# Splitting the layernorm tile load from its statistics and issuing those loads earlier, in the first and third phases and at the second-to-third hand-over

A Trainium2 kernel in raw Bass, reviewed for correctness before it was run.

## The reference

~~~python
import numpy as np
import jax
import jax.numpy as jnp
def _softmax(x, axis=-1):
    return jax.nn.softmax(x, axis=axis)
def _gelu(x):
    return jax.nn.gelu(x, approximate=True)
def _silu(x):
    return jax.nn.silu(x)
def _sigmoid(x):
    return jax.nn.sigmoid(x)
def _layernorm(x, axis=-1, eps=1e-05):
    m = jnp.mean(x, axis=axis, keepdims=True)
    v = jnp.var(x, axis=axis, keepdims=True)
    return (x - m) / jnp.sqrt(v + eps)
def _scatter_add(tgt, idx, src, axis=0):
    return tgt.at[idx].add(src)
def _segment_sum(src, seg, n):
    return jax.ops.segment_sum(src, seg, n)
kernel_name = 'mk_flamingo_gated_d2_seqx_r4_c6ae40'
def setup_inputs(seed: int=0):
    np.random.seed(seed)
    _w = jnp.asarray
    def _rec_inputs():
        import jax
        import jax.numpy as jnp
        _rk = jax.random.key(seed)
        x = -0.0002928 + 1 * jax.random.normal(jax.random.fold_in(_rk, 1), (16, 128, 512), jnp.float32)
        _lenS = 128 - jax.random.randint(jax.random.fold_in(_rk, 7), (16,), 0, max(1, 128 // 4) + 1, jnp.int32)
        _lenS2 = 128 - jax.random.randint(jax.random.fold_in(_rk, 8), (16,), 0, max(1, 128 // 4) + 1, jnp.int32)
        _ctx_512P = jax.random.normal(jax.random.fold_in(_rk, 11), (16, 16, 128), jnp.float32)
        _ctx_512c = jax.random.dirichlet(jax.random.fold_in(_rk, 511), 0.3 * jnp.ones((16,), jnp.float32), (16, 128))
        _ctx_512t = jnp.einsum('bsk,bkd->bsd', _ctx_512c, _ctx_512P)
        _ctx_512t = _ctx_512t * jax.lax.rsqrt(jnp.mean(jnp.square(_ctx_512t)) + 1e-12) * 0.953939
        ctx_512 = 0.000227908 + 0.99994 * (_ctx_512t + 0.3 * jax.random.normal(jax.random.fold_in(_rk, 611), (16, 128, 128), jnp.float32))
        _g = jax.random.normal(jax.random.fold_in(_rk, 9001), (2, 2), jnp.float32)
        _g = jnp.sign(_g) * jnp.maximum(jnp.abs(_g), 1.0) + (_g == 0) * 1.0
        g_xattn = _g[0]
        g_ffn = _g[1]
        return (x, ctx_512, g_xattn, g_ffn)
    x, ctx_512, g_xattn, g_ffn = _rec_inputs()
    def _L0_xattn_setup():
        import jax, jax.numpy as jnp
        import numpy as np
        B, S, L = (2, 256, 256)
        DIM_Q, H, K, D_C, D_CQ, R = (512, 16, 128, 128, 384, 64)
        def _rope_tables(seq_len, dim, dtype):
            inv_freq = 1.0 / 10000.0 ** (jnp.arange(0, dim, 2, dtype=dtype) / dim)
            t = jnp.arange(seq_len, dtype=dtype)
            freqs = t[:, None] * inv_freq[None, :]
            sin = jnp.repeat(jnp.sin(freqs), 2, axis=-1)
            cos = jnp.repeat(jnp.cos(freqs), 2, axis=-1)
            return (sin, cos)
        def _rotate_half(x):
            h = x.shape[-1] // 2
            return jnp.concatenate([-x[..., h:], x[..., :h]], axis=-1)
        key = jax.random.key(seed)
        ks = jax.random.split(key, 8)
        s_in = 1.0 / np.sqrt(DIM_Q)
        s_k = 1.0 / np.sqrt(K)
        s_cq = 1.0 / np.sqrt(D_CQ)
        s_c = 1.0 / np.sqrt(D_C)
        return {'hidden_q': jax.random.normal(ks[0], (B, S, DIM_Q), jnp.float32), 'kv_c': jax.random.normal(ks[1], (B, L, D_C), jnp.float32), 'Wq': jax.random.normal(ks[2], (H * K, DIM_Q), jnp.float32) * s_in, 'w_kc_q': jax.random.normal(ks[3], (H, K, D_CQ), jnp.float32) * s_k, 'w_kc_kv': jax.random.normal(ks[4], (H, K, D_C), jnp.float32) * s_k, 'W_qr': jax.random.normal(ks[5], (H, D_CQ, R), jnp.float32) * s_cq / np.sqrt(R), 'W_kr': jax.random.normal(ks[6], (H, D_C, R), jnp.float32) * s_c, 'Wo': jax.random.normal(ks[7], (DIM_Q, H * K), jnp.float32) * s_k}
    _L0_xattn_all = _L0_xattn_setup()
    _L0_xattn_in = {k: v for k, v in _L0_xattn_all.items() if k in ('Wq', 'w_kc_q', 'w_kc_kv', 'W_qr', 'W_kr', 'Wo')}
    del _L0_xattn_all
    def _L0_ffn_setup():
        import jax, jax.numpy as jnp
        import numpy as np
        E = 8
        K = 2
        D = 512
        F = 2048
        R = 16
        SCALING = 32.0 / 16.0
        def gelu_new(x):
            return jax.nn.gelu(x, approximate=True)
        key = jax.random.key(seed)
        ks = jax.random.split(key, 9)
        std = 0.02
        hidden_states = jax.random.normal(ks[0], (1, 256, D), dtype=jnp.float32)
        Wr = jax.random.normal(ks[1], (D, E), dtype=jnp.float32) * std
        br = jnp.zeros((E,), dtype=jnp.float32)
        W1 = jax.random.normal(ks[2], (D, F), dtype=jnp.float32) * std
        b1 = jnp.zeros((F,), dtype=jnp.float32)
        W2 = jax.random.normal(ks[3], (F, D), dtype=jnp.float32) * std
        b2 = jnp.zeros((D,), dtype=jnp.float32)
        A1 = jax.random.normal(ks[4], (E, R, D), dtype=jnp.float32) * std
        B1 = jax.random.normal(ks[5], (E, F, R), dtype=jnp.float32) * std
        A2 = jax.random.normal(ks[6], (E, R, F), dtype=jnp.float32) * std
        B2 = jax.random.normal(ks[7], (E, D, R), dtype=jnp.float32) * std
        return {'hidden_states': hidden_states, 'Wr': Wr, 'br': br, 'W1': W1, 'b1': b1, 'W2': W2, 'b2': b2, 'A1': A1, 'B1': B1, 'A2': A2, 'B2': B2}
    _L0_ffn_all = _L0_ffn_setup()
    _L0_ffn_in = {k: v for k, v in _L0_ffn_all.items() if k in ('Wr', 'br', 'W1', 'b1', 'W2', 'b2', 'A1', 'B1', 'A2', 'B2')}
    del _L0_ffn_all
    def _L1_xattn_setup():
        import jax, jax.numpy as jnp
        import numpy as np
        B, S, H, NH, L = (2, 512, 512, 16, 128)
        HD = H // NH
        key = jax.random.key(seed)
        k1, k2, k3, k4, k5 = jax.random.split(key, 5)
        scale = 0.02
        return {'q': jax.random.normal(k1, (B, S, H), dtype=jnp.float32), 'latent_kv': jax.random.normal(k2, (B, S, L), dtype=jnp.float32), 'Wq': jax.random.normal(k3, (H, H), dtype=jnp.float32) * scale, 'Wkv_expand': jax.random.normal(k4, (2 * H, L), dtype=jnp.float32) * scale, 'Wout': jax.random.normal(k5, (H, H), dtype=jnp.float32) * scale}
    _L1_xattn_all = _L1_xattn_setup()
    _L1_xattn_in = {k: v for k, v in _L1_xattn_all.items() if k in ('Wq', 'Wkv_expand', 'Wout')}
    del _L1_xattn_all
    def _L1_ffn_setup():
        import jax, jax.numpy as jnp
        import numpy as np
        B, S, D, K, R = (4, 512, 512, 8, 64)
        key = jax.random.key(seed)
        ks = jax.random.split(key, 7)
        x = jax.random.normal(ks[0], (B, S, D), dtype=jnp.float32)
        U = jax.random.normal(ks[1], (K, D, R), dtype=jnp.float32) * 0.02
        V = jax.random.normal(ks[2], (K, R, D), dtype=jnp.float32) * 0.02
        W1 = jax.random.normal(ks[3], (D, D), dtype=jnp.float32) * 0.02
        b1 = jnp.zeros((D,), dtype=jnp.float32)
        W2 = jax.random.normal(ks[4], (D, K), dtype=jnp.float32) * 0.02
        b2 = jnp.zeros((K,), dtype=jnp.float32)
        return {'x': x, 'U': U, 'V': V, 'W1': W1, 'b1': b1, 'W2': W2, 'b2': b2}
    _L1_ffn_all = _L1_ffn_setup()
    _L1_ffn_in = {k: v for k, v in _L1_ffn_all.items() if k in ('U', 'V', 'W1', 'b1', 'W2', 'b2')}
    del _L1_ffn_all
    return {'x': x, 'ctx_512': ctx_512, 'g_xattn': g_xattn, 'g_ffn': g_ffn, 'L0_xattn_Wq': _L0_xattn_in['Wq'], 'L0_xattn_w_kc_q': _L0_xattn_in['w_kc_q'], 'L0_xattn_w_kc_kv': _L0_xattn_in['w_kc_kv'], 'L0_xattn_W_qr': _L0_xattn_in['W_qr'], 'L0_xattn_W_kr': _L0_xattn_in['W_kr'], 'L0_xattn_Wo': _L0_xattn_in['Wo'], 'L0_ffn_Wr': _L0_ffn_in['Wr'], 'L0_ffn_br': _L0_ffn_in['br'], 'L0_ffn_W1': _L0_ffn_in['W1'], 'L0_ffn_b1': _L0_ffn_in['b1'], 'L0_ffn_W2': _L0_ffn_in['W2'], 'L0_ffn_b2': _L0_ffn_in['b2'], 'L0_ffn_A1': _L0_ffn_in['A1'], 'L0_ffn_B1': _L0_ffn_in['B1'], 'L0_ffn_A2': _L0_ffn_in['A2'], 'L0_ffn_B2': _L0_ffn_in['B2'], 'L1_xattn_Wq': _L1_xattn_in['Wq'], 'L1_xattn_Wkv_expand': _L1_xattn_in['Wkv_expand'], 'L1_xattn_Wout': _L1_xattn_in['Wout'], 'L1_ffn_U': _L1_ffn_in['U'], 'L1_ffn_V': _L1_ffn_in['V'], 'L1_ffn_W1': _L1_ffn_in['W1'], 'L1_ffn_b1': _L1_ffn_in['b1'], 'L1_ffn_W2': _L1_ffn_in['W2'], 'L1_ffn_b2': _L1_ffn_in['b2']}
def reference(x, ctx_512, g_xattn, g_ffn, L0_xattn_Wq, L0_xattn_w_kc_q, L0_xattn_w_kc_kv, L0_xattn_W_qr, L0_xattn_W_kr, L0_xattn_Wo, L0_ffn_Wr, L0_ffn_br, L0_ffn_W1, L0_ffn_b1, L0_ffn_W2, L0_ffn_b2, L0_ffn_A1, L0_ffn_B1, L0_ffn_A2, L0_ffn_B2, L1_xattn_Wq, L1_xattn_Wkv_expand, L1_xattn_Wout, L1_ffn_U, L1_ffn_V, L1_ffn_W1, L1_ffn_b1, L1_ffn_W2, L1_ffn_b2):
    import jax
    import jax.numpy as jnp
    def _L0_xattn_ref(hidden_q, kv_c, Wq, w_kc_q, w_kc_kv, W_qr, W_kr, Wo):
        import jax, jax.numpy as jnp
        import numpy as np
        B, S, L = (2, 256, 256)
        DIM_Q, H, K, D_C, D_CQ, R = (512, 16, 128, 128, 384, 64)
        def _rope_tables(seq_len, dim, dtype):
            inv_freq = 1.0 / 10000.0 ** (jnp.arange(0, dim, 2, dtype=dtype) / dim)
            t = jnp.arange(seq_len, dtype=dtype)
            freqs = t[:, None] * inv_freq[None, :]
            sin = jnp.repeat(jnp.sin(freqs), 2, axis=-1)
            cos = jnp.repeat(jnp.cos(freqs), 2, axis=-1)
            return (sin, cos)
        def _rotate_half(x):
            h = x.shape[-1] // 2
            return jnp.concatenate([-x[..., h:], x[..., :h]], axis=-1)
        b, s, _ = hidden_q.shape
        l = kv_c.shape[1]
        q_hk = (hidden_q @ Wq.T).reshape(b, s, H, K)
        q_big = jnp.einsum('bshk,hkq->bshq', q_hk, w_kc_q)
        sin, cos = _rope_tables(l, D_C, kv_c.dtype)
        kv_rope = kv_c * cos[None] + _rotate_half(kv_c) * sin[None]
        q_r = jnp.einsum('bshq,hqr->bhsr', q_big, W_qr)
        k_r = jnp.einsum('bld,hdr->bhlr', kv_rope, W_kr)
        scores = jnp.einsum('bhsr,bhlr->bhsl', q_r, k_r)
        attn = jax.nn.softmax(scores, axis=-1)
        ctx_c = jnp.einsum('bhsl,bld->bhsd', attn, kv_rope)
        ctx_lat = jnp.einsum('bhsd,hkd->bshk', ctx_c, w_kc_kv)
        out = ctx_lat.reshape(b, s, H * K) @ Wo.T
        return out
    def _L0_ffn_ref(hidden_states, Wr, br, W1, b1, W2, b2, A1, B1, A2, B2):
        import jax, jax.numpy as jnp
        import numpy as np
        E = 8
        K = 2
        D = 512
        F = 2048
        R = 16
        SCALING = 32.0 / 16.0
        def gelu_new(x):
            return jax.nn.gelu(x, approximate=True)
        B, S, Dm = hidden_states.shape
        x = hidden_states.reshape(-1, Dm)
        probs = jax.nn.softmax(x @ Wr + br, axis=-1)
        w, idx = jax.lax.top_k(probs, K)
        combine = jnp.einsum('tk,tke->te', w, jax.nn.one_hot(idx, E, dtype=x.dtype))
        base_h1 = x @ W1 + b1
        t1 = jnp.einsum('td,erd->ter', x, A1)
        l1 = jnp.einsum('ter,efr->tef', t1, B1) * SCALING
        a = gelu_new(base_h1[:, None, :] + l1)
        ca = a * combine[:, :, None]
        mix = ca.sum(axis=1)
        t2 = jnp.einsum('tef,erf->ter', ca, A2)
        l2 = jnp.einsum('ter,edr->td', t2, B2) * SCALING
        out = mix @ W2 + combine.sum(-1, keepdims=True) * b2 + l2
        return out.reshape(B, S, Dm)
    def _L1_xattn_ref(q, latent_kv, Wq, Wkv_expand, Wout):
        import jax, jax.numpy as jnp
        import numpy as np
        B, S, H, NH, L = (2, 512, 512, 16, 128)
        HD = H // NH
        b, sq, _ = q.shape
        sk = latent_kv.shape[1]
        qp = q @ Wq.T
        kv = latent_kv @ Wkv_expand.T
        k, v = jnp.split(kv, 2, axis=-1)
        qh = qp.reshape(b, sq, NH, HD).transpose(0, 2, 1, 3)
        kh = k.reshape(b, sk, NH, HD).transpose(0, 2, 1, 3)
        vh = v.reshape(b, sk, NH, HD).transpose(0, 2, 1, 3)
        inv_sqrt_d = 1.0 / jnp.sqrt(jnp.float32(HD))
        scores = jnp.einsum('bhqd,bhkd->bhqk', qh, kh) * inv_sqrt_d
        causal = jnp.tril(jnp.ones((sq, sk), dtype=bool))
        scores = jnp.where(causal, scores, jnp.finfo(scores.dtype).min)
        attn = jax.nn.softmax(scores, axis=-1)
        out = jnp.einsum('bhqk,bhkd->bhqd', attn, vh)
        out = out.transpose(0, 2, 1, 3).reshape(b, sq, H)
        return out @ Wout.T
    def _L1_ffn_ref(x, U, V, W1, b1, W2, b2):
        import jax, jax.numpy as jnp
        import numpy as np
        B, S, D, K, R = (4, 512, 512, 8, 64)
        h = jax.nn.relu(jnp.einsum('bsd,de->bse', x, W1) + b1)
        alpha = jax.nn.softmax(jnp.einsum('bse,ek->bsk', h, W2) + b2, axis=-1)
        vx = jnp.einsum('krd,bsd->bskr', V, x)
        uvx = jnp.einsum('kdr,bskr->bskd', U, vx)
        out = jnp.einsum('bsk,bskd->bsd', alpha, uvx)
        return out
    x = x + jnp.tanh(g_xattn[0]) * _L0_xattn_ref(_layernorm(x, axis=-1), ctx_512, L0_xattn_Wq, L0_xattn_w_kc_q, L0_xattn_w_kc_kv, L0_xattn_W_qr, L0_xattn_W_kr, L0_xattn_Wo)
    x = x + jnp.tanh(g_ffn[0]) * _L0_ffn_ref(_layernorm(x, axis=-1), L0_ffn_Wr, L0_ffn_br, L0_ffn_W1, L0_ffn_b1, L0_ffn_W2, L0_ffn_b2, L0_ffn_A1, L0_ffn_B1, L0_ffn_A2, L0_ffn_B2)
    x = x + jnp.tanh(g_xattn[1]) * _L1_xattn_ref(_layernorm(x, axis=-1), ctx_512, L1_xattn_Wq, L1_xattn_Wkv_expand, L1_xattn_Wout)
    x = x + jnp.tanh(g_ffn[1]) * _L1_ffn_ref(_layernorm(x, axis=-1), L1_ffn_U, L1_ffn_V, L1_ffn_W1, L1_ffn_b1, L1_ffn_W2, L1_ffn_b2)
    return x
_drawn_inputs = setup_inputs
def setup_inputs(seed=0):
    import zlib
    import numpy as np
    out = dict(_drawn_inputs(seed))
    spreads = {'g_ffn': (-1.0, 0.6),
     'L0_ffn_br': (0.0, 0.8),
     'L0_ffn_b1': (0.0, 0.8),
     'L0_ffn_b2': (0.0, 2.0),
     'L1_ffn_b1': (0.0, 2.0),
     'L1_ffn_b2': (0.0, 2.0)}
    factors = {'L0_ffn_Wr': 6.497,
     'L0_ffn_A1': 8.0,
     'L0_ffn_B1': 8.0,
     'L0_ffn_A2': 8.0,
     'L0_ffn_B2': 8.0,
     'L1_xattn_Wq': 64.0,
     'L1_ffn_U': 4.455,
     'L1_ffn_V': 4.486,
     'L1_ffn_W1': 8.0,
     'L1_ffn_W2': 8.0,
     'L1_xattn_Wkv_expand': 8.0,
     'L1_xattn_Wout': 8.0}
    for name, (base, spread) in spreads.items():
        noise = np.random.default_rng([zlib.crc32(name.encode()), seed]).standard_normal(out[name].shape)
        drawn = base * np.exp(spread * noise) if base else spread * noise
        out[name] = jnp.asarray(drawn.astype(out[name].dtype))
    for name, factor in factors.items():
        out[name] = (out[name] * factor).astype(out[name].dtype)
    return out
~~~

## The kernel before

This version passed the check below.

Parts that the change does not touch are left out, as marked.

~~~python
from contextlib import ExitStack
import numpy as np
import concourse.bass as bass
from concourse import mybir
ALU = mybir.AluOpType
ACT = mybir.ActivationFunctionType
AX = mybir.AxisListType.X
F32 = mybir.dt.float32
FR = mybir.dt.float32r
BF16 = mybir.dt.bfloat16
U32 = mybir.dt.uint32
NT = 2048
D = 512
NM = 4
EPS = 1e-5
NDS = 24
class Op:
    def __init__(self, eng, fn, waits):
        self.eng, self.fn, self.waits = eng, fn, waits
        self.marked = False
        self.sem = self.val = None
class Queue:
# ... lines 23 to 94 left out
def build(nc, i, out):
    ctx = ExitStack()
    with ctx:
        def sem(name):
            return ctx.enter_context(nc.semaphore(name))
        def sb(name, shape, dt, st=None):
            return (st or ctx).enter_context(nc.sbuf_tensor(name, shape, dt))
        PE, DVE, AC, PL = (Queue(sem(n)) for n in ("s_pe", "s_dve", "s_act", "s_pool"))
        SP = DmaQueue([sem(f"s_dma{k}") for k in range(NDS)])
        bank = [Buf(ctx.enter_context(nc.psum_tensor(f"bank{k}", [128, 512], F32))) for k in range(8)]
        AR = sb("AR", [128, 32768], FR)
        XT0 = sb("XT0", [128, 4096], FR)
        STG = sb("STG", [128, 3456], F32)
        XR = sb("XR", [128, 5, 512], F32)
# ... lines 109 to 119 left out
        MSK = sb("MSK", [128, 2, 512], F32)
# ... lines 121 to 124 left out
        MM = sb("MM", [128, 4, 24], F32)
# ... lines 126 to 132 left out
        TM = sb("TM", [128, 4, 512], FR, st12)
        WAB = sb("WAB", [128, 2112], FR, st12)
        SEL = sb("SEL", [128, 4, 128], FR, st12)
        with ExitStack() as st1:
            PT = sb("PT", [128, 2048], FR, st1)
            Pb = sb("Pb", [128, 1024], F32, st1)
            CT = sb("CT", [128, 2048], FR, st1)
# ... lines 140 to 143 left out
            Q = sb("Q", [128, 512], F32, st1)
            K = sb("K", [128, 512], F32, st1)
            kvr = sb("kvr", [128, 4, 128], F32, st1)
        AH = sb("AH", [128, 6144], FR, st12)
        BA = sb("BA", [128, 3, 4, 128], FR, st12)
        WAh, WAl, B2h, B2l = WAB[:, 0:544], WAB[:, 544:1088], WAB[:, 1088:1600], WAB[:, 1600:2112]
        scr = [nc.dram_tensor(f"scr{k}", [NT, D], F32, kind="Internal").ap() for k in range(3)]
        xs = [i["x"], scr[0], scr[1], scr[2], out]
        stored = [[None] * 16 for _ in range(5)]
        xr = Ring([Buf(XR[:, k, :]) for k in range(5)])
        slots = [Buf(STG[:, 512 * k:512 * k + 512]) for k in range(6)]
        def load(dst, src, *waits):
            return SP.do(lambda e: e.dma_start(dst, src), *waits)
        def mm(o, w, x, start, stop, *waits):
            return PE.do(lambda e: e.matmul(o, w, x, start=start, stop=stop, skip_group_check=True), *waits)
        def mm3(o, w, x, start, stop, *waits):
            mm(o, w[1], x[0], start, False, *waits)
            mm(o, w[0], x[1], False, False)
            return mm(o, w[0], x[0], False, stop)
        def tr(o, x, *waits):
            return PE.do(lambda e: e.transpose(o, x, ident[:, :]), *waits)
        def act(o, x, func, *waits, **kw):
            return AC.do(lambda e: e.activation(o, x, func, **kw), *waits)
        def tt(q, o, a, b, op, *waits):
            return q.do(lambda e: e.tensor_tensor(out=o, in0=a, in1=b, op=op), *waits)
        def ts(q, o, a, s1, s2, op0, op1, *waits):
            if op1 is None:
                return q.do(lambda e: e.tensor_scalar(out=o, in0=a, scalar1=s1, scalar2=None, op0=op0), *waits)
            return q.do(lambda e: e.tensor_scalar(out=o, in0=a, scalar1=s1, scalar2=s2, op0=op0, op1=op1), *waits)
        def stt(q, o, a, s, b, op0, op1, *waits):
            return q.do(lambda e: e.scalar_tensor_tensor(out=o, in0=a, scalar=s, in1=b, op0=op0, op1=op1), *waits)
        def copy(q, o, x, *waits):
            if q is AC:
                return act(o, x, ACT.Copy, *waits)
            return q.do(lambda e: e.tensor_copy(o, x), *waits)
        def red(o, x, op, *waits):
            return DVE.do(lambda e: e.tensor_reduce(out=o, in_=x, axis=AX, op=op), *waits)
        def recip(o, x, *waits):
            return DVE.do(lambda e: e.reciprocal(o, x), *waits)
        def split(hq, lq, hi, lo, x, *waits):
            h = copy(hq, hi, x, *waits)
            return tt(lq, lo, x, hi.bitcast(F32), ALU.subtract, h)
        def bc(ap, n):
            return ap.unsqueeze(2).to_broadcast([128, ap.shape[1], n])
        def wsplit(slot, src, n, hi, lo, *free, hq=None, rearr=None):
            raw = slot.ap[:, 0:n]
            ld = load(raw, src, slot.free)
            rv = rearr(raw) if rearr else raw
            op = split(hq or PL, PL, hi, lo, rv, ld, free)
            slot.free = [op]
            return op
        ld_id = load(ident[:, :], i["ident"])
        ld_g = load(g4[:, :], i["g4"])
        o_mh = PL.do(lambda e: e.memset(mhalf[:, :], -0.5))
        o_tg = act(tg[:, :], g4[:, :], ACT.Tanh, ld_g)
        PE.wait(ld_id, load(idb[:, :], i["identb"]), load(mkb[:, :], i["maskb"]))
        XTs = {0: Buf(XT0)}
        def halves(t, n):
            return t[:, 0:n], t[:, n:2 * n]
        lns = {}
        def ln_pre(ph, m, tb):
            par, t = (4 * ph + m) % 2, 4 * m + tb
            b = xr.take()
            ld = load(b.ap, xs[ph][128 * t:128 * t + 128, :], b.free, stored[ph][t])
            a1 = DVE.do(lambda e: e.bn_stats(st6[:, tb, :], b.ap), ld)
            a2 = DVE.do(lambda e: e.bn_aggr(mv[:, par, tb, :], st6[:, tb, :]), a1)
            a3 = ts(DVE, ve[:, par, tb:tb + 1], mv[:, par, tb, 1:2], EPS, None, ALU.add, None, a2)
            a4 = tt(PL, rstd[:, par, tb:tb + 1], ve[:, par, tb:tb + 1], mhalf[:, 0:1], ALU.pow, a3, o_mh)
            lns[ph, m, tb] = (b, a4)
        def ln_norm(ph, m, tb):
            par = (4 * ph + m) % 2
            b, a4 = lns[ph, m, tb]
            a5 = ts(DVE, b.ap, b.ap, mv[:, par, tb, 0:1], rstd[:, par, tb:tb + 1], ALU.subtract, ALU.mult, a4)
            lns[ph, m, tb] = (b, a5)
        def ln_turn(ph, m, tb, xt, ring):
            b, a5 = lns.pop((ph, m, tb))
            k = ring.take()
            for c in range(4):
                o = tr(k.ap[:, 128 * c:128 * c + 128], b.ap[:, 128 * c:128 * c + 128], k.free if c == 0 else None, a5)
            b.free = [o]
            v = xt.ap[:, :].rearrange("p (h c t) -> p h c t", h=2, c=4)[:, :, :, 128 * tb:128 * tb + 128]
            kv_ = k.ap[:, :].rearrange("p (c t) -> p c t", c=4)
            lo = split(AC, DVE, v[:, 0], v[:, 1], kv_, o, xt.free)
            k.free = [lo]
            if tb == 3:
                xt.ready = lo
                xt.free = []
            return lo
        def xh(xt, c, sl=None):
            v = xt.ap[:, :].rearrange("p (h c t) -> p h c t", h=2, c=4)
            if sl is None:
                return v[:, 0, c, :], v[:, 1, c, :]
            return v[:, 0, c, sl], v[:, 1, c, sl]
        def last_ops():
            return [q.ops[-1] for q in (PE, DVE, AC, PL) if q.ops]
        def barrier():
            w = last_ops()
            for q in (DVE, AC, PL, SP):
                q.wait([x for x in w if x.eng is not q])
        def ar(o, n):
            return AR[:, o:o + n]
        XTs[1] = Buf(AR[:, 26624:30720])
        KVT = AR[:, 30720:31744]
        KVL = AR[:, 31744:32768]
        WKR = AR[:, 24576:26624]
        kvc = MSK[:, 0, :].rearrange("p (b d) -> p b d", b=4)
        tB = MSK[:, 1, :].rearrange("p (b d) -> p b d", b=4)
        ring4 = Ring(bank[4:8])
        for tb in range(4):
            ln_pre(0, 0, tb)
        ld_cs = load(cs[:, :, :], i["cs"])
        fr = {"kvc": [], "kvr": [], "tB": [], "KVT": [], "KVL": [], "Q": [], "K": [], "Pb": [[], []],
              "PT": [[], []], "CT": [[], []], "Msb": [], "sm": [[], []]}
        rd = {}
        def kv_rope(m):
            ld = load(kvc[:, :, :], i["ctx"][512 * m:512 * m + 512, :].rearrange("(b l) d -> l b d", b=4), fr["kvc"])
            cb = cs[:, 0, :].unsqueeze(1).to_broadcast([128, 4, 128])
            sl = cs[:, 1, 0:64].unsqueeze(1).to_broadcast([128, 4, 64])
            sr = cs[:, 1, 64:128].unsqueeze(1).to_broadcast([128, 4, 64])
            a = tt(PL, kvr[:, :, :], kvc[:, :, :], cb, ALU.mult, ld, ld_cs, fr["kvr"])
            b = tt(PL, tB[:, :, 0:64], kvc[:, :, 64:128], sl, ALU.mult, fr["tB"])
            c = tt(PL, tB[:, :, 64:128], kvc[:, :, 0:64], sr, ALU.mult)
# ... lines 266 to 282 left out
        AREG = [dict(ready=None, A=(ar(3072 * p, 512), ar(3072 * p + 512, 512)),
                     G=[(ar(3072 * p + 1024 + 512 * j, 512), ar(3072 * p + 2048 + 512 * j, 512)) for j in range(2)])
# ... lines 285 to 291 left out
        def prep_load(p):
            return [
                load(sKq.ap, i["kcqT"][p], sKq.free), load(sWr.ap, i["Wqr"][p], sWr.free),
                load(sWq.ap, i["Wq0"][p], sWq.free), load(sKc.ap, i["kckv"][p], sKc.free),
                load(sWo.ap, i["WoT"][p], sWo.free)]
        def prep_a(p, lds):
            kq = sKq.ap.rearrange("p (h c k) -> p h c k", h=2, c=3)
# ... lines 299 to 359 left out
        def p1_scores(u):
# ... lines 361 to 368 left out
            for j in range(2):
                S = sm[:, j, :]
                mx = red(S[:, 0:4], ks[j].ap[:, :].rearrange("p (b l) -> p b l", b=4), ALU.max, o, fr["sm"][j])
                nbs.append(ts(DVE, S[:, 0:4], S[:, 0:4], -1.0, None, ALU.mult, None, mx))
            for j in range(2):
                S, k = sm[:, j, :], ks[j]
                P_ = Pb[:, 512 * j:512 * j + 512]
# ... lines 376 to 419 left out
        def p1_wo(u, cts, half):
            m, p = divmod(u, 8)
            for b in (2 * half, 2 * half + 1):
                for j in range(2):
                    n = 2 * b + j
                    s, s2 = slice(128 * n, 128 * n + 128), slice(1024 + 128 * n, 1152 + 128 * n)
                    o = mm3(bank[b].ap[:, :], (CT[:, s], CT[:, s2]), AREG[p]["G"][j], p == 0 and j == 0, p == 7 and j == 1,
                            (bank[b].free if p == 0 else None, cts[b // 2], AREG[p]["Gready"]) if j == 0 else None)
                if b % 2 == 1:
# ... lines 429 to 433 left out
        kept = {}
        def final_load(ph, m, ring):
            for t in range(4 * m, 4 * m + 4):
                b = ring.take()
                kept[ph, t] = b, load(b.ap, xs[ph][128 * t:128 * t + 128, :], b.free, stored[ph][t])
        def final(ph, m, tb, coef, o, acc):
            t = 4 * m + tb
            b, ld = kept.pop((ph, t))
            f = stt(DVE, b.ap, acc.ap[:, :], coef, b.ap, ALU.mult, ALU.add, ld, o, o_tg)
            acc.free = [f]
            s = SP.do(lambda e: e.dma_start(xs[ph + 1][128 * t:128 * t + 128, :], b.ap), f)
            b.free = [s]
            stored[ph + 1][t] = s
        a1b, a2b, rbc, b2b = (STG[:, 1280 + 512 * k:1792 + 512 * k] for k in range(4))
        f2 = {"TM": [], "rt": [], "sel": []}
        wab = []
        def router_load():
# ... lines 451 to 453 left out
            raw = slots[2].ap
            ld = load(raw[0:24, :], i["sel"], used)
            f2["sel"] = copy(PL, SEL[0:24, :, :].rearrange("p a n -> p (a n)"), raw[0:24, :], ld)
            f2["a1"] = sBA.free = [f2["sel"]]
            for b in fslots:
                b.free = [used, f2["sel"]]
            f2["c"] = [load(brb[:, :], i["br"]), load(io8[:, :], i["iota8"]),
                       load(b1c[:, :], i["b1c"]), load(b2b, i["b2b"], used)]
            wab.append(wsplit(slots[0], i["WA"][:, 0:272], 272, WAh[:, 0:272], WAl[:, 0:272]))
            wab.append(wsplit(slots[1], i["WA"][:, 272:544], 272, WAh[:, 272:544], WAl[:, 272:544]))
# ... lines 464 to 490 left out
        def router(es, par):
            S = lambda k: sc[:, k, :]
# ... lines 493 to 501 left out
            r1 = recip(S(2), m8[:, :, 0])
            q2 = tt(DVE, w12c[:, par, :], m8[:, :, 0], m8[:, :, 1], ALU.add)
            iob = io8[:, :].unsqueeze(1).to_broadcast([128, 4, 8])
            e1 = tt(DVE, mA, iob, bc(ixf[:, :, 0], 8), ALU.is_equal, c)
# ... lines 506 to 508 left out
            e2 = ts(DVE, mB, mB, 2.0, None, ALU.mult, None, e2)
            w2 = ts(DVE, w12c[:, par, :], w12c[:, par, :], tg[:, 1:2], None, ALU.mult, None, q2, o_tg)
            w1 = ts(DVE, w1c[:, par, :], m8[:, :, 0], tg[:, 1:2], None, ALU.mult, None)
            r = tt(DVE, mR, mB, bc(S(3), 8), ALU.mult, r, e2)
            f = tt(DVE, mB, mB, mA, ALU.subtract, r, e1)
            f2["rt"] = [f]
            rd["w", par] = [w1, w2]
            return f
        def mask_turn(f, ring):
# ... lines 518 to 552 left out
        FB = [(ar(2048 * f, 512), ar(2048 * f + 512, 512), ar(2048 * f + 1024, 512), ar(2048 * f + 1536, 512))
# ... lines 554 to 557 left out
        def fload(f, *free):
            for k, src in enumerate((i["W1L"][f], i["W2"][128 * f:128 * f + 128, :])):
                b = fslots.pop(0)
                fslots.append(b)
                fpend.append((f, k, b, load(b.ap, src, b.free), free))
        def fsplit(hq):
            while fpend:
                f, k, b, ld, free = fpend.pop(0)
                op = split(hq, PL, FB[f][2 * k], FB[f][2 * k + 1], b.ap, ld, free)
                b.free = [op]
                fready[f] = [fready[f], op]
        barady = {}
        bafree = []
        def ba_load(F):
            f = F % 16
            b = F % 3
            raw = sBA.ap
            ld1 = load(raw[:, 0:128], i["B1T"][:, 128 * f:128 * f + 128], sBA.free)
            ld2 = load(raw[:, 128:256], i["A2T"][128 * f:128 * f + 128, :], sBA.free)
            v = BA[:, b, :, :].rearrange("p (k h) n -> p k h n", k=2)
            r2 = raw.rearrange("p (k n) -> p k n", k=2)
# ... lines 579 to 585 left out
        for tb in range(4):
            ln_turn(0, 0, tb, XTs[0], ring4)
            if tb == 1:
                e = prep_a(0, lds)
        kv_turn(d0)
        kv_split(d0)
        wk = Buf(Pb[:, 0:1024])
        ldk = load(wk.ap, i["WkrT"])
        hi, lo = halves(WKR, 1024)
        rd["WKR"] = split(PL, PL, hi, lo, wk.ap, ldk)
        fr["Pb"] = [[rd["WKR"]], [rd["WKR"]]]
        prep_b(0, lds, e)
        NU = 32
        ns_, pts_, cts_ = {}, {}, {}
        kvd = {0: d0}
        p2ptr = [0]
        for u in range(NU + 3):
            m, p = divmod(u, 8)
            nl = None
            ph, nm = (0, m + 1) if m + 1 < NM else (1, 0)
            if u < NU and 3 <= p <= 6:
                ln_norm(ph, nm, p - 3)
            if u + 1 < 8:
                nl = prep_load(u + 1)
                ne = prep_a(u + 1, nl)
            if 1 <= u <= NU:
                ns_[u - 1] = p1_scores(u - 1)
            if u < NU:
                p1_q(u)
                p1_k(u)
            if u >= 3:
                p1_wo(u - 3, cts_.pop(u - 3), 1)
            if nl is not None:
                prep_b(u + 1, nl, ne)
            if 2 <= u <= NU + 1:
                cts_[u - 2] = p1_pv(u - 2, pts_.pop(u - 2))
                if (u - 2) % 8 == 7 and (u - 2) // 8 + 1 < NM:
                    kv_split(kvd[(u - 2) // 8 + 1])
            if u < NU and p == 7 and m + 1 < NM:
                kv_turn(kvd[m + 1])
            if u < NU and 3 <= p <= 6:
                ln_turn(ph, nm, p - 3, XTs[nm % 2], ring4)
            if u < NU and 2 <= p <= 5:
                ln_pre(ph, nm, p - 2)
            if u == 8:
                router_load()
            if u < NU and p == 6 and m + 1 < NM:
                kvd[m + 1] = kv_rope(m + 1)
            if 1 <= u <= NU:
                pts_[u - 1] = p1_turn(ns_.pop(u - 1))
            if 2 <= u <= NU + 1:
                p1_wo(u - 2, cts_[u - 2], 0)
            if u < NU and p == 7:
                final_load(0, m, xr)
            fsplit(AC if u < 32 else PL)
            if u == 31:
                f2["a1"] = f2["a1"] + fslots[0].free + fslots[1].free + fslots[2].free + fslots[3].free
                f2["a2"] = f2["a1"]
                fslots = slots[0:2]
                lg, t1 = router_mm(ring4)
            if u == 32:
                fR = router(router_turn(lg, ring4), 0)
            if u == 33:
                lM = mask_turn(fR, ring4)
                f2["MSK"] = [fr["kvc"], fr["tB"]]
                bafree[:] = [fr["Q"], fr["K"], fr["kvr"]]
                for F in range(2):
                    ba_load(F)
            if u - 3 >= 24:
                q = u - 3 - 24
                w = [AREG[q]["Glast"], AREG[q]["Alast"]]
                n = 0
                while n < len(fslots) // 2 and 2048 * (p2ptr[0] + 1) <= 3072 * (q + 1):
                    fload(p2ptr[0], w)
                    p2ptr[0] += 1
                    n += 1
        masks_b(masks_a(t1, lM, ring4))
        p1_end = PE.ops[-1]
        ringZ = Ring([bank[6], bank[7]])
        AC.wait(f2["c"])
        DVE.wait(f2["c"])
        PE.wait(f2["c"])
        xt = XTs[0]
        AHf = [[AH[:, 3072 * k + 512 * j:3072 * k + 512 * j + 512] for j in range(6)] for k in range(2)]
        ahfree = [[fr["PT"], fr["Pb"]], [fr["CT"], fr["Msb"], fr["sm"]]]
        zb = {}
        def stA0(F):
            f = F % 16
            k = ringZ.take()
# ... lines 675 to 687 left out
        def stB(F, g1):
# ... lines 689 to 695 left out
            H = AHf[F % 2]
# ... lines 697 to 715 left out
        def stCm(F, s3, tbs):
            m, f = divmod(F, 16)
            H = AHf[F % 2]
# ... lines 719 to 722 left out
            if tbs[-1] == 3:
                ahfree[F % 2] = [o]
                if m == NM - 1:
                    flast[f] = o
        def stC(F, s2, s3):
# ... lines 728 to 736 left out
        def tail_b(ab):
# ... lines 738 to 740 left out
            return s
        def tail_mm(s):
            os_ = []
            for tb in range(4):
                sl = slice(128 * tb, 128 * tb + 128)
                os_.append(mm3(bank[tb].ap[:, :], (AHf[1][0][:, sl], AHf[1][1][:, sl]), (B2h, B2l), False, True, s, wab))
            ahfree[1] = [os_[-1]]
            return os_
        def tail_load(m):
            bs = []
            for tb in range(4):
                t = 4 * m + tb
                b = xr.take()
                bs.append((b, load(b.ap, xs[1][128 * t:128 * t + 128, :], b.free, stored[1][t])))
            return bs
        def tail_x(m, bs):
            return [(b, stt(DVE, b.ap, b2b, w12c[:, m % 2, tb:tb + 1], b.ap, ALU.mult, ALU.add, ld, rd["w", m % 2], f2["c"]))
                    for tb, (b, ld) in enumerate(bs)]
        def tail_out(m, os_, bs):
            for tb in range(4):
                t = 4 * m + tb
                b, e = bs[tb]
                f = stt(DVE, b.ap, bank[tb].ap[:, :], w1c[:, m % 2, tb:tb + 1], b.ap, ALU.mult, ALU.add, e, os_[tb])
                bank[tb].free = [f]
                s_ = SP.do(lambda e, t=t, b=b: e.dma_start(xs[2][128 * t:128 * t + 128, :], b.ap), f)
                b.free = [s_]
                stored[2][t] = s_
        WV = (ar(0, 512), ar(512, 512))
        G3 = []
        for g in range(4):
            o = 1024 + 2304 * g
            G3.append(dict(Q=(ar(o, 512), ar(o + 512, 512)), K=(ar(o + 1024, 128), ar(o + 1152, 128)),
                           O=(ar(o + 1280, 512), ar(o + 1792, 512)), ready=[]))
# ... lines 774 to 798 left out
        NF = 64
# ... lines 800 to 802 left out
        for F in range(NF):
            m, f_ = divmod(F, 16)
            nxt = (1, m + 1) if m + 1 < NM else (2, 0)
            if 10 <= f_ <= 13:
                ln_pre(*nxt, f_ - 10)
            if 11 <= f_ <= 14:
                ln_norm(*nxt, f_ - 11)
            if m == NM - 1 and f_ >= 6:
                for _ in range(2 if f_ % 2 else 1):
                    if pieces:
                        p3_piece()
            if f_ < 14:
                ss[F] = stB(F, g1s.pop(F))
                if tails:
                    mp, s, bs = tails.pop()
                    tail_out(mp, tail_mm(s), bs)
                if F + 1 not in zb:
                    stA0(F + 1)
                g1s[F + 1] = stA1(F + 1)
# ... lines 822 to 825 left out
            elif f_ == 14:
                ss[F] = stB(F, g1s.pop(F))
                stA0(F + 1)
                g1s[F + 1] = stA1(F + 1)
                ln_turn(*nxt, 0, xt, Pick(zb[F]))
                s2, s3 = ss.pop(F - 1)
                stCu(F - 1, s2)
                ba_next(F)
                ln_turn(*nxt, 1, xt, Pick(zb[F]))
                stCm(F - 1, s3, range(4))
                ln_turn(*nxt, 2, xt, Pick(zb[F]))
            else:
                bs = tail_load(m)
# ... lines 839 to 841 left out
                ba_next(F)
                ln_turn(*nxt, 3, xt, Pick(zb[F - 1]))
                stCm(F - 1, s3, range(4))
                bs = tail_x(m, bs)
                if m + 1 < NM:
                    r7 = Ring([zb[F - 1], zb[F]])
                    lg, t1 = router_mm(r7)
# ... lines 849 to 851 left out
                ba_next(F + 1)
                if m + 1 < NM:
                    stA0(F + 1)
                    lM = mask_turn(fR, r7)
# ... lines 856 to 862 left out
                else:
                    stCm(F, s3, range(4))
                    last_tail = tail_b(ab), bs
            if f_ >= 1 and F < 16:
                fsplit(AC)
            if F < 16 and f_ >= 1 and p2ptr[0] < 16:
                fload(p2ptr[0], p1_end)
                p2ptr[0] += 1
# ... lines 871 to 875 left out
        while pieces:
            p3_piece()
        ctxb = xr.take()
        ld_cx = load(ctxb.ap.rearrange("p (b d) -> p b d", b=4), i["ctx"][0:512, :].rearrange("(b l) d -> l b d", b=4), ctxb.free)
        w2s = sb("w2s", [128, 4, 8], F32)
        b14 = sb("b14", [128, 4], F32)
# ... lines 882 to 887 left out
        OT = AR[:, 28672:32768].rearrange("p (h g n) -> p h g n", h=2, g=4)
        CXT = AR[:, 26624:27648].rearrange("p (h n) -> p h n", h=2)
        XF = sb("XF", [128, 4, 512], F32, st3)
        xf = Ring([Buf(XF[:, k, :]) for k in range(4)])
        sm3 = sb("sm3", [128, 4, 8], F32, st3)
        f3 = {"Q": [last_tail[0]], "K": [last_tail[0]], "CXT": [flast[15]],}
        ring8 = Ring([bank[k] for k in (6, 7, 4, 5, 0, 1, 2, 3)])
        SC3 = float(1.0 / np.sqrt(np.float32(32)))
        def p3_ctx_load(m):
            b = xr.take()
            return b, load(b.ap.rearrange("p (b d) -> p b d", b=4),
                           i["ctx"][512 * m:512 * m + 512, :].rearrange("(b l) d -> l b d", b=4), b.free)
        def p3_ctx(m, xb, ld):
            k = ring8.take()
            for b in range(4):
                s = slice(128 * b, 128 * b + 128)
                o = tr(k.ap[:, s], xb.ap[:, s], (k.free, ld) if b == 0 else None)
            xb.free = [o]
            l = split(AC, DVE, CXT[:, 0, :], CXT[:, 1, :], k.ap[:, :], o, f3["CXT"])
# ... lines 907 to 942 left out
        def p3_scores(u):
            ks, ns, os_ = [ring8.take() for _ in range(4)], [], []
            kq = ring8.take() if u + 1 < 16 else None
            for half in range(2):
# ... lines 947 to 949 left out
                for b in range(4):
                    s = slice(128 * b, 128 * b + 128)
                    for j in (2 * half, 2 * half + 1):
                        o = mm(ks[j].ap[:, s], Q3[32 * j:32 * j + 32, s], K3[32 * j:32 * j + 32, s], False, True)
                os_.append(o)
                if kq:
                    oq = p3_q(u + 1, kq, (2 * half, 2 * half + 1))
            def largest(j):
                S, k = sm3[:, j, :], ks[j]
                mx = red(S[:, 0:4], k.ap[:, :].rearrange("p (h l) -> p h l", h=4), ALU.max, os_[j // 2], f3["sm"][j])
                return ts(DVE, S[:, 0:4], S[:, 0:4], -SC3, None, ALU.mult, None, mx)
            nbs = {0: largest(0), 1: largest(1)}
            for j in range(4):
                k, nb = ks[j], nbs[j]
                S = sm3[:, j, :]
                P_ = P3[:, u % 2, 512 * j:512 * j + 512]
# ... lines 966 to 975 left out
                ns.append(n_)
            f3["Q"] = f3["K"] = [o]
            if kq:
                p3_qout(u + 1, kq, oq)
            return ns
        def p3_turn(u, ns):
            es = []
            for b in range(4):
                k = ring8.take()
                for n in range(4):
                    s = slice(512 * b + 128 * n, 512 * b + 128 * n + 128)
                    o = tr(k.ap[:, 128 * n:128 * n + 128], P3[:, u % 2, s], (k.free, ns[b]) if n == 0 else None)
                f3["P"][u % 2][b] = [o]
                e = copy(AC if b % 2 else DVE, PT3[:, 512 * b:512 * b + 512], k.ap[:, :], o, f3["PT"][b])
                k.free = [e]
                es.append(e)
            return es
        def p3_av(u, pts):
            m, g = divmod(u, 4)
            k = ring8.take()
            for b in range(4):
                for j in range(4):
                    h = 4 * g + j
                    o = mm(k.ap[32 * j:32 * j + 32, 128 * b:128 * b + 128], V3[:, b, 32 * h:32 * h + 32],
                           PT3[:, 512 * j + 128 * b:512 * j + 128 * b + 128], True, True,
                           (k.free, pts, rd["V", m]) if j + b == 0 else None)
            f3["PT"] = [[o] for _ in range(4)]
            if g == 3:
                f3["V"] = [o]
            l = split(AC, DVE, OT[:, 0, g, :], OT[:, 1, g, :], k.ap[:, :], o, f3["OT"])
            k.free = [l]
            rd["OT", g] = l
        def p3_wo(m):
            for b in range(4):
                s = slice(128 * b, 128 * b + 128)
                k = ring8.take()
                for g in range(4):
                    o = mm3(k.ap[:, :], (OT[:, 0, g, s], OT[:, 1, g, s]), G3[g]["O"], g == 0, g == 3,
                            (k.free if g == 0 else None, rd["OT", g], G3[g]["Oready"]))
                final(2, m, b, tg[:, 2:3], o, k)
            f3["OT"] = [o]
        kq = ring8.take()
        p3_qout(0, kq, p3_q(0, kq, range(4)))
        p3_ctx(0, ctxb, ld_cx)
        p3_k(0)
        tail_out(NM - 1, tail_mm(last_tail[0]), last_tail[1])
        ends = last_ops()
        f3.update({"V": ends, "OT": ends, "P": [[ends] * 4, [ends] * 4], "PT": [ends] * 4, "sm": [ends] * 4})
        XTs[1] = Buf(AR[:, 22528:26624])
        for b in [XTs[1]] + slots[2:] + xf.bufs:
            b.free = ends
        ld4 = [load(w2s[:, :, :], i["W2E"], ends), load(b14[:, :], i["b14"]), load(b24[:, :], i["b24"])]
        p3_v(0)
        w4 = []
        for kind, (hi, lo), name in (("E", E4, "W1E"), ("V", V4, "VT"), ("U", U4, "U")):
            for c in range(4):
                w4.append((kind, c, hi[:, 512 * c:512 * c + 512], lo[:, 512 * c:512 * c + 512], i[name][c]))
        r4 = {"E": [], "V": [], "U": []}
        n4 = [0]
        def w4_load():
            if w4:
                kind, c, hi, lo, src = w4.pop(0)
                r4[kind].append(wsplit(slots[n4[0] % 6], src, 512, hi, lo))
                n4[0] += 1
        ns_ = {}
        for u in range(18):
            m, g = divmod(u, 4)
            nxt = (2, m + 1, XTs[(m + 1) % 2]) if m + 1 < NM else (3, 0, XTs[0])
            tiles = ((0,), (1, 2), (3,))
            if u >= 2:
                pts = p3_turn(u - 2, ns_.pop(u - 2))
            if u < 16 and g < 3:
                for tb in tiles[g]:
                    ln_pre(nxt[0], nxt[1], tb)
            if 1 <= u <= 16:
                ns_[u - 1] = p3_scores(u - 1)
            if 0 < u < 16:
                p3_k(u)
            if u < 16 and g:
                for tb in tiles[g - 1]:
                    ln_turn(nxt[0], nxt[1], tb, nxt[2], ring8)
            if u < 16 and g == 3 and m + 1 < NM:
                p3_ctx(m + 1, *cxl)
            if u >= 2:
                p3_av(u - 2, pts)
            if u > 4 and g == 1 and m < NM:
                p3_v(m)
            if u < 16 and g == 3:
                final_load(2, m, xf)
            if u >= 2 and g == 1:
                p3_wo(m - 1)
            if u < 16 and g < 3:
                for tb in tiles[g]:
                    ln_norm(nxt[0], nxt[1], tb)
            if u < 16 and g == 2 and m + 1 < NM:
                cxl = p3_ctx_load(m + 1)
            if u >= 2:
                w4_load()
        while w4:
            w4_load()
        st3.close()
        barrier()
        st4 = ExitStack()
        H4 = sb("H4", [128, 4, 512], F32, st4)
        VX = sb("VX", [128, 2, 512], F32, st4)
        VT4 = AR[:, 0:2048].rearrange("p (b n) -> p b n", b=2)
        X4 = sb("X4", [128, 8, 512], F32, st4)
        x4ld, x4free = {}, [[] for _ in range(8)]
        al = sb("al", [128, 4, 8], F32, st4)
        s4 = sb("s4", [128, 2, 4], F32, st4)
        for q in (AC, DVE):
            q.wait(ld4)
        f4 = {"H": [], "VX": [[], []], "VT": [[], []], "al": []}
        h3 = lambda t, c: t[:, 512 * c:512 * c + 512]
        def p4_h(m):
            xt = XTs[m % 2]
            es = []
            for eb in range(4):
                k = ring8.take()
                for c in range(4):
                    s = slice(512 * eb + 128 * c, 512 * eb + 128 * c + 128)
                    o = mm3(k.ap[:, :], (E4[0][:, s], E4[1][:, s]), xh(xt, c), c == 0, c == 3,
                            (k.free, xt.ready, r4["E"][eb]) if c == 0 else None)
                e = act(H4[:, eb, :], k.ap[:, :], ACT.Relu, o, f4["H"], bias=b14[:, eb:eb + 1], scale=1.0)
                k.free = [e]
                es.append(e)
            return es
        def p4_logits(es):
            k = ring8.take()
            for tb in range(4):
                for c in range(4):
                    o = mm(k.ap[:, 8 * tb:8 * tb + 8], H4[:, c, 128 * tb:128 * tb + 128], w2s[:, c, :], c == 0, c == 3,
                           (k.free, es, ld4) if tb + c == 0 else None)
            f4["H"] = [o]
            a = tt(DVE, al[:, :, :], k.ap[:, 0:32].rearrange("p (t k) -> p t k", t=4),
                   b24[:, :].unsqueeze(1).to_broadcast([128, 4, 8]), ALU.add, o, f4["al"])
            k.free = [a]
            a = red(s4[:, 0, :], al[:, :, :], ALU.max, a)
            a = tt(DVE, al[:, :, :], al[:, :, :], bc(s4[:, 0, :], 8), ALU.subtract, a)
# ... lines 1115 to 1118 left out
        def ln4_load(m):
            for tb in range(4):
                t, n = 4 * m + tb, 4 * (m % 2) + tb
                x4ld[t] = load(X4[:, n, :], xs[3][128 * t:128 * t + 128, :], x4free[n], stored[3][t])
        def ln4_pre(m, tb):
            par, t = m % 2, 4 * m + tb
            x = X4[:, 4 * (m % 2) + tb, :]
            a1 = DVE.do(lambda e: e.bn_stats(st6[:, tb, :], x), x4ld[t])
            a2 = DVE.do(lambda e: e.bn_aggr(mv[:, par, tb, :], st6[:, tb, :]), a1)
            a3 = ts(DVE, ve[:, par, tb:tb + 1], mv[:, par, tb, 1:2], EPS, None, ALU.add, None, a2)
            lns[3, m, tb] = tt(PL, rstd[:, par, tb:tb + 1], ve[:, par, tb:tb + 1], mhalf[:, 0:1], ALU.pow, a3)
        def ln4_norm(m, tb):
            par = m % 2
            b = xr.take()
            a5 = ts(DVE, b.ap, X4[:, 4 * (m % 2) + tb, :], mv[:, par, tb, 0:1], rstd[:, par, tb:tb + 1],
                    ALU.subtract, ALU.mult, lns[3, m, tb], b.free)
            lns[3, m, tb] = (b, a5)
        def p4_vx(m, tb, a):
            xt = XTs[m % 2]
# ... lines 1138 to 1157 left out
        def p4_out(m, tb, l):
# ... lines 1159 to 1166 left out
            k.free = [f]
            s_ = SP.do(lambda e: e.dma_start(xs[4][128 * t:128 * t + 128, :], X4[:, n, :]), f)
            x4free[n] = [s_]
            stored[4][t] = s_
        ln4_load(0)
        last = None
        for m in range(NM):
            es = p4_h(m)
            if last:
                p4_out(m - 1, 2, last[2])
                p4_out(m - 1, 3, last[3])
            a = p4_logits(es)
            more = m + 1 < NM
            if more:
                ln4_load(m + 1)
# ... lines 1182 to 1185 left out
            for tb in range(5):
                if more and tb < 4:
                    ln4_norm(m + 1, tb)
                if tb < 4:
                    vs[tb] = p4_vx(m, tb, a)
                if tb >= 1:
                    ls[tb - 1] = p4_turn(tb - 1, vs[tb - 1])
                if more and tb < 4:
                    ln_turn(3, m + 1, tb, XTs[(m + 1) % 2], ring8)
                if more and tb < 2:
                    ln4_pre(m + 1, tb + 2)
                if 2 <= tb < 4:
                    p4_out(m, tb - 2, ls[tb - 2])
            last = ls
        p4_out(NM - 1, 2, last[2])
        p4_out(NM - 1, 3, last[3])
        st4.close()
        for q in (PE, DVE, AC, PL):
# ... lines 1204 to 1218 left out
        def _(e):
            SP.emit(e)
            for op in flat(stored):
                e.wait_ge(op.sem, op.val)
def rope_tables():
# ... lines 1224 to 1229 left out
def kernel(**inputs):
# ... lines 1231 to 1233 left out
    I = {k: np.asarray(v) for k, v in inputs.items()}
    C = np.ascontiguousarray
# ... lines 1236 to 1281 left out
    for name, v in a.items():
        arrays[f"in_{name}_dram"] = v
        aps[name] = nc.dram_tensor(f"in_{name}_dram", v.shape, mybir.dt.from_np(v.dtype), kind="ExternalInput").ap()
    out = nc.dram_tensor("out_0_dram", (NT, D), F32, kind="ExternalOutput").ap()
# ... lines 1286 to 1289 left out
~~~

## The change

The change takes the DMA load out of `ln_pre` into a new `ln_load`, so a layernorm tile of the next macro-tile can be fetched about one trip before its `bn_stats` needs it. `ln_pre` still loads for itself when no early load was made. Early loads go into the phase-0 unit loop and the phase-2 attention loop. At the hand-over the tail matmuls move ahead of `p3_k(0)`, and the first load of the next macro-tile is issued ahead of the tail's stores, so the DMA queue does not hold it behind them.

~~~diff
--- before.py
+++ after.py
@@ -200,12 +200,17 @@
         XTs = {0: Buf(XT0)}
         def halves(t, n):
             return t[:, 0:n], t[:, n:2 * n]
         lns = {}
+        def ln_load(ph, m, tb):
+            t = 4 * m + tb
+            b = xr.take()
+            lns[ph, m, tb] = b, load(b.ap, xs[ph][128 * t:128 * t + 128, :], b.free, stored[ph][t])
         def ln_pre(ph, m, tb):
-            par, t = (4 * ph + m) % 2, 4 * m + tb
-            b = xr.take()
-            ld = load(b.ap, xs[ph][128 * t:128 * t + 128, :], b.free, stored[ph][t])
+            par = (4 * ph + m) % 2
+            if (ph, m, tb) not in lns:
+                ln_load(ph, m, tb)
+            b, ld = lns[ph, m, tb]
             a1 = DVE.do(lambda e: e.bn_stats(st6[:, tb, :], b.ap), ld)
             a2 = DVE.do(lambda e: e.bn_aggr(mv[:, par, tb, :], st6[:, tb, :]), a1)
             a3 = ts(DVE, ve[:, par, tb:tb + 1], mv[:, par, tb, 1:2], EPS, None, ALU.add, None, a2)
             a4 = tt(PL, rstd[:, par, tb:tb + 1], ve[:, par, tb:tb + 1], mhalf[:, 0:1], ALU.pow, a3, o_mh)
@@ -626,8 +631,10 @@
             if u < NU and 3 <= p <= 6:
                 ln_turn(ph, nm, p - 3, XTs[nm % 2], ring4)
             if u < NU and 2 <= p <= 5:
                 ln_pre(ph, nm, p - 2)
+            if u < NU and 2 <= p <= 4:
+                ln_load(ph, nm, p - 1)
             if u == 8:
                 router_load()
             if u < NU and p == 6 and m + 1 < NM:
                 kvd[m + 1] = kv_rope(m + 1)
@@ -1016,10 +1023,12 @@
             f3["OT"] = [o]
         kq = ring8.take()
         p3_qout(0, kq, p3_q(0, kq, range(4)))
         p3_ctx(0, ctxb, ld_cx)
+        os_ = tail_mm(last_tail[0])
         p3_k(0)
-        tail_out(NM - 1, tail_mm(last_tail[0]), last_tail[1])
+        ln_load(2, 1, 0)
+        tail_out(NM - 1, os_, last_tail[1])
         ends = last_ops()
         f3.update({"V": ends, "OT": ends, "P": [[ends] * 4, [ends] * 4], "PT": [ends] * 4, "sm": [ends] * 4})
         XTs[1] = Buf(AR[:, 22528:26624])
         for b in [XTs[1]] + slots[2:] + xf.bufs:
@@ -1066,8 +1075,11 @@
                 p3_wo(m - 1)
             if u < 16 and g < 3:
                 for tb in tiles[g]:
                     ln_norm(nxt[0], nxt[1], tb)
+            if u < 15:
+                for tb in ((1, 2), (3,), (), (0,))[g]:
+                    ln_load(*(nxt[0:2] if g < 3 else ((2, m + 2) if m + 2 < NM else (3, 0))), tb)
             if u < 16 and g == 2 and m + 1 < NM:
                 cxl = p3_ctx_load(m + 1)
             if u >= 2:
                 w4_load()
~~~

## The check

The check is the build for the chip, then a run in the instruction-level simulator with its race detector on. The run must end, and the outputs must be finite and agree with the reference within bounds. The ways it can end:

A. it passes
B. a data race: two accesses to the same memory (SBUF, PSUM or DRAM) that nothing orders, a PSUM bank conflict among them
C. a semaphore race: a wait that different increments can meet, or an increment or clear that is not ordered with a wait and can change what the wait sees
D. deadlock or hang: instructions wait on each other for ever, whether the build finds the cycle, the simulator stops, or the run times out
E. NaN or inf turns up in an output or on the way
F. wrong values: finite, but they differ from the reference by more than the check allows
G. a read of memory that was never written or still holds another tile's data, or an access out of bounds
H. the build refuses the kernel: no space, an operand or instruction that the hardware rules do not allow, or a check of the builder such as low-precision accumulation
I. the chip stops the program with an error

## The review, before the run

The riskiest resource is `xr`, a ring of five SBUF buffers. Its class is not shown, so plain rotation is assumed. A user waits on `b.free` when it takes a buffer, and `b.free` is rewritten only when the last user is recorded. A take recorded before the previous holder's release therefore waits on a stale list.

**Phase 0 loop.** The order of takes is unchanged.
- Prologue: the four `ln_pre` calls take buffers 0-3, and `ln_turn` frees all four.
- u=2: `ln_pre` takes 4 and `ln_load` takes 0. u=3 takes 1 and u=4 takes 2.
- u=7: `final_load` takes 3, 4, 0, 1. Buffers 4, 0 and 1 were released by `ln_turn` at u=3, 4 and 5.
- u=9: `p1_wo(u - 2, ..., 0)` releases 3 and 4. u=10: `p1_wo(u - 3, ..., 1)` releases 0 and 1 before that trip's `ln_pre` takes 2 and `ln_load` takes 3.

Every take follows its release. The (1,0) loads at u=26 to 28 read `stored[1][1..3]`, set by u=10. Safe.

**`lns` bookkeeping.** The entry goes from (b, ld) to (b, a4) to (b, a5) and is then popped. The `not in lns` test cannot meet a later stage of the same key. Safe.

**Phase 2 loop (third phase).** The new order per macro-tile is tb0 (previous g=3), tb1 and tb2 (g=0), tb3 (g=1), ctx (g=2). That is five takes, as before.
- Releases are tb0 at g=1, tb1 and tb2 at g=2, tb3 and ctx at g=3. Each reuse comes later in program order.
- At u=11, `(3, 0)` needs `stored[3][0]`, recorded at u=5.
- `if u < 15` leaves no stray load.

Safe in the steady state.

**Hand-over.** This place deserves the least trust. Let the last four layernorm tiles of phase 1, `ln_pre(2,0,0..3)` at f_=10..13, hold a, a+1, a+2, a+3.
- f_=14 frees a, a+1 and a+2.
- `bs = tail_load(m)` at f_=15 takes a+4, a, a+1, a+2.
- `ln_turn(*nxt, 3, ...)` frees a+3, and `ctxb = xr.take()` takes it.

All five buffers are now allotted. `p3_ctx(0, ctxb, ld_cx)` releases a+3, but the next buffer in rotation is a+4, which is `bs[0]`.

The old code reached that take in `ln_pre(2,1,0)` at u=0, after `tail_out` had set `b.free = [s_]`. The new code runs `ln_load(2, 1, 0)` before `tail_out(NM - 1, os_, last_tail[1])`.

At that point `b.free` on a+4 predates `tail_load`, and `stored[2][4]` belongs to an earlier macro-tile. Neither wait covers the tail:
- `tail_x` leaves x plus the bias term in that buffer.
- `tail_out` still has to read and rewrite it with `stt(DVE, b.ap, bank[tb].ap[:, :], ..., b.ap, ...)`, then store it as rows of t=12.

The DVE operation waits only on `e` and `os_[tb]`, not on the new load. The load waits on neither, and nothing visible makes SP wait for `os_`. So a DMA write to `XR[:, k, :]` is unordered with a DVE read and write of the same bytes, and with the store's read.

In values, t=12 could receive the raw x of t=4, or `bn_stats` for (2,1,0) could read the tail result. The race detector should report before the comparison. An extra hidden take would not rescue this, because it would have collided with `bs` in the passing version too.

**`tail_mm` before `p3_k(0)`.** `tail_mm` writes banks 0-3. `ring8` starts at 6, 7, 4, 5, so the two earlier takes and a single take by `p3_k` stay off them. PE order within `ends` still covers `tail_mm`. Safe.

**Deadlock.** Every wait names an operation recorded earlier and the queues are in order, so no cycle can form. The DMA semaphores rotate over 24. That class is hidden but unchanged, and a reordered load goes through the same `SP.do`.

**Shapes, dtypes, numerics.** Unchanged.

Chances: A 9%, B 80%, C 2%, D 1%, E 1%, F 5%, G 1%, H 1%, I 0%.

Forecast: B

## The result

The version failed with a data race.

~~~text
RaceCondition: Single-core race (core 0)
WRITE(XR) without proper synchronization with prior op WRITE(XR) that updates s_dma11 to 224, but this WRITE only waited on s_dma11 >= 208. Both are SDMA packets (numbered per (queue, engine) ring, over the whole run, in the order their producers registered them): prior is packets on HWDGE queue of SP (qSPDynamicHW) engines 0,1,2,3,4,5,6,7,8,9,10,11,12,13,14,15 (#323 on engine 0); current is packets on HWDGE queue of SP (qSPDynamicHW) engines 0,1,2,3,4,5,6,7,8,9,10,11,12,13,14,15 (#328 on engine 0): same ring (engine 0), but no packet from #323 up to (not including) #328 carries DMB or WB, and [cut]
Prior Instruction I-15433 :  SP DMACopy wait:S[s_dma11]>=208 out=[dt.float32@XR_set+2048:[[2560, 128], [1, 512]]] in=[dt.float32@scr0_set+786432:[[512, 128], [1, 512]]] queue=qSPDynamicHW mode=Copy oob_is_err=True cce_op=AluOpType.bypass single_packet=False ant_dge_precooked=True  update:S[s_dma11]+=16
Current Instruction I-15447 :  SP DMACopy wait:S[s_dma16]>=208 out=[dt.float32@XR_set+2048:[[2560, 128], [1, 512]]] in=[dt.float32@scr1_set+262144:[[512, 128], [1, 512]]] queue=qSPDynamicHW mode=Copy oob_is_err=True cce_op=AluOpType.bypass single_packet=False ant_dge_precooked=True  update:S[s_dma16]+=16
~~~

## The repair

A later version passed the same check. Against the failing version:

~~~diff
--- before.py
+++ after.py
@@ -634,45 +634,48 @@
                 ln_pre(ph, nm, p - 2)
             if u < NU and 2 <= p <= 4:
                 ln_load(ph, nm, p - 1)
             if u == 8:
                 router_load()
             if u < NU and p == 6 and m + 1 < NM:
                 kvd[m + 1] = kv_rope(m + 1)
             if 1 <= u <= NU:
                 pts_[u - 1] = p1_turn(ns_.pop(u - 1))
+            if u == 33:
+                lM = mask_turn(fR, ring4)
             if 2 <= u <= NU + 1:
                 p1_wo(u - 2, cts_[u - 2], 0)
+            if u == 34:
+                masks_b(st)
             if u < NU and p == 7:
                 final_load(0, m, xr)
             fsplit(AC if u < 32 else PL)
             if u == 31:
                 f2["a1"] = f2["a1"] + fslots[0].free + fslots[1].free + fslots[2].free + fslots[3].free
                 f2["a2"] = f2["a1"]
                 fslots = slots[0:2]
                 lg, t1 = router_mm(ring4)
             if u == 32:
                 fR = router(router_turn(lg, ring4), 0)
             if u == 33:
-                lM = mask_turn(fR, ring4)
+                st = masks_a(t1, lM, ring4)
                 f2["MSK"] = [fr["kvc"], fr["tB"]]
                 bafree[:] = [fr["Q"], fr["K"], fr["kvr"]]
                 for F in range(2):
                     ba_load(F)
             if u - 3 >= 24:
                 q = u - 3 - 24
                 w = [AREG[q]["Glast"], AREG[q]["Alast"]]
                 n = 0
                 while n < len(fslots) // 2 and 2048 * (p2ptr[0] + 1) <= 3072 * (q + 1):
                     fload(p2ptr[0], w)
                     p2ptr[0] += 1
                     n += 1
-        masks_b(masks_a(t1, lM, ring4))
         p1_end = PE.ops[-1]
         ringZ = Ring([bank[6], bank[7]])
         AC.wait(f2["c"])
         DVE.wait(f2["c"])
         PE.wait(f2["c"])
         xt = XTs[0]
         AHf = [[AH[:, 3072 * k + 512 * j:3072 * k + 512 * j + 512] for j in range(6)] for k in range(2)]
         ahfree = [[fr["PT"], fr["Pb"]], [fr["CT"], fr["Msb"], fr["sm"]]]
         zb = {}
@@ -1020,20 +1023,20 @@
                     o = mm3(k.ap[:, :], (OT[:, 0, g, s], OT[:, 1, g, s]), G3[g]["O"], g == 0, g == 3,
                             (k.free if g == 0 else None, rd["OT", g], G3[g]["Oready"]))
                 final(2, m, b, tg[:, 2:3], o, k)
             f3["OT"] = [o]
         kq = ring8.take()
         p3_qout(0, kq, p3_q(0, kq, range(4)))
         p3_ctx(0, ctxb, ld_cx)
         os_ = tail_mm(last_tail[0])
         p3_k(0)
+        tail_out(NM - 1, os_, last_tail[1])
         ln_load(2, 1, 0)
-        tail_out(NM - 1, os_, last_tail[1])
         ends = last_ops()
         f3.update({"V": ends, "OT": ends, "P": [[ends] * 4, [ends] * 4], "PT": [ends] * 4, "sm": [ends] * 4})
         XTs[1] = Buf(AR[:, 22528:26624])
         for b in [XTs[1]] + slots[2:] + xf.bufs:
             b.free = ends
         ld4 = [load(w2s[:, :, :], i["W2E"], ends), load(b14[:, :], i["b14"]), load(b24[:, :], i["b24"])]
         p3_v(0)
         w4 = []
         for kind, (hi, lo), name in (("E", E4, "W1E"), ("V", V4, "VT"), ("U", U4, "U")):
@@ -1063,28 +1066,28 @@
             if u < 16 and g:
                 for tb in tiles[g - 1]:
                     ln_turn(nxt[0], nxt[1], tb, nxt[2], ring8)
             if u < 16 and g == 3 and m + 1 < NM:
                 p3_ctx(m + 1, *cxl)
             if u >= 2:
                 p3_av(u - 2, pts)
             if u > 4 and g == 1 and m < NM:
                 p3_v(m)
+            if u < 15:
+                for tb in ((1, 2), (3,), (), (0,))[g]:
+                    ln_load(*(nxt[0:2] if g < 3 else ((2, m + 2) if m + 2 < NM else (3, 0))), tb)
             if u < 16 and g == 3:
                 final_load(2, m, xf)
             if u >= 2 and g == 1:
                 p3_wo(m - 1)
             if u < 16 and g < 3:
                 for tb in tiles[g]:
                     ln_norm(nxt[0], nxt[1], tb)
-            if u < 15:
-                for tb in ((1, 2), (3,), (), (0,))[g]:
-                    ln_load(*(nxt[0:2] if g < 3 else ((2, m + 2) if m + 2 < NM else (3, 0))), tb)
             if u < 16 and g == 2 and m + 1 < NM:
                 cxl = p3_ctx_load(m + 1)
             if u >= 2:
                 w4_load()
         while w4:
             w4_load()
         st3.close()
         barrier()
         st4 = ExitStack()
~~~

## Which parts matter

Each of these was run through the same check:

- only the part of the repair at lines 1029 to 1030 (from `ln_load(2, 1, 0)`) of the failing version: passed the check
- only the part of the repair at lines 1072 to 1072 (from `if u < 16 and g == 3:`) of the failing version: failed with a data race, as before
- only the part of the repair at lines 1079 to 1081 (from `if u < 15:`) of the failing version: failed with a data race, as before

## Why

The fault is the position of `ln_load(2, 1, 0)` ahead of `tail_out(NM - 1, os_, last_tail[1])`. The load takes an `XR` buffer that the last phase-1 tail still holds.

**Which buffers.** The offsets in the message count elements. `XR_set+2048` is 2048 / 512 = 4, the fifth buffer of `XR`.
- The prior write comes from `scr0` at 786432 / 512 = row 1536, which is t=12. That is `tail_load(m)` for m=3, tb=0.
- The current write comes from `scr1` at 262144 / 512 = row 512, which is t=4. That is `ln_load(2, 1, 0)`.

**How far apart.** With `NDS = 24`, a semaphore that reaches 224 is on its fourteenth use.
- The prior DMA is 13 × 24 + 11 = 323 and the current one is 13 × 24 + 16 = 328. These match the printed packet numbers.
- The four DMAs between them match the loads of `tail_load` for tb=1, 2 and 3, and `ld_cx`.
- So the five takes from `tail_load` tb=0 to `ctxb = xr.take()` use up the five-buffer ring. The next take returns to the first of those buffers. This agrees with plain rotation, though the `Ring` class is left out.

**Why nothing orders them.** `ln_load` waits on `b.free` and `stored[ph][t]` as they stand when it is recorded.
- `tail_load` waits on `b.free` but does not change it. Only `tail_out` sets `b.free = [s_]` for this holder.
- Before `tail_out`, the list still names an older release. By rotation that is the store of t=11, whose tile took the buffer five takes before `tail_load` took it for t=12.
- `stored[2][4]` is the store of an earlier macro-tile.

Neither wait reaches the t=12 load, so SP knows only `s_dma11 >= 208` where 224 is needed. The checker reports the two loads first. The DVE operations in `tail_x` and `tail_out`, and the store, lack an edge to the new load for the same reason.

In the passing version, `ln_pre(2, 1, 0)` took this buffer in the u=0 trip, after `tail_out` had recorded its store. Splitting the load out was not the error. Moving the take above the previous holder's release was.

**The repair.** The swap puts `tail_out` first and `ln_load(2, 1, 0)` second. Then `b.free` names the t=12 store. That store waits on the `stt` in `tail_out`, which waits on `e` from `tail_x`, which waits on the t=12 load. The new load therefore follows every use of the buffer.

This is a cure, because the missing dependency now exists. It gives up issuing this load ahead of the tail's stores. The hoisted `tail_mm` stays where the change put it.

The run of the swap alone, lines 1029 to 1030, passed. The two other parts that were run, both concerned with moving the p3 loop's `ln_load` ahead of `final_load`, failed as before. The moves of `mask_turn`, `masks_a` and `masks_b` were not run alone. The swap passes without them, so the fault does not depend on them.

The evidence does not settle what values the failing version would have produced. The checker stopped it first.

## On a chip

It could do harm on a chip. The Trainium skill's DMA page says that DMAs on one engine and queue are not ordered in completion and that only the completion semaphore orders them. By the code, unless the load lands after the t=12 store has read the buffer, that store carries wrong rows, the statistics for t=4 are taken from the wrong data, or both; this was not run on a chip.

## The review in hindsight

The review forecast the right letter and the right place. The deciding step was to count the five ring slots across the hand-over: "All five buffers are now allotted", then "the next buffer in rotation is a+4, which is `bs[0]`". Comparing that take with the line that sets `b.free = [s_]` showed the stale wait list, and the tool's t=12 and t=4 offsets confirm both ends.

One small flaw: it named the new load against the DVE read and write and the store's read. The pair reported first was the new load against the `tail_load` write of the same buffer. That load hangs on the same missing release, so it belonged in the list.

## What to carry to other kernels

When a change moves a buffer take earlier, list the takes and releases of that ring in the order in which the code records them, and include the hand-over between phases. A wait list read at the take covers a holder only if that holder's release has already been recorded. Here five takes filled a five-slot ring, and the sixth came one line before the release it needed. Two DMA writes of the same bytes on the same queue, as here, do not stand in for that edge: the Trainium skill's DMA page gives only the completion semaphore as ordering.
